# A change to a kernel

A Trainium2 kernel in Tile. Each change is traced through the code before it is run; then its result is given, and at the end why.

## The inputs

From the reference program:

~~~python
kernel_name = 'mk_sandwich_d1_jaxref_r4_25b501'
~~~

The reference program's inputs, by name, type and shape:

~~~text
L0_attn_hidden_states: float32 [16, 512, 256]
L0_attn_Wq: float32 [256, 256]
L0_attn_bq: float32 [256]
L0_attn_Wk: float32 [256, 256]
L0_attn_bk: float32 [256]
L0_attn_Wv: float32 [256, 256]
L0_attn_bv: float32 [256]
L0_ffn_ln_gamma: float32 [256]
L0_ffn_ln_beta: float32 [256]
L0_ffn_abel_w: float32 [256, 256]
L0_ffn_abel_b: float32 [256]
L0_ffn_moe_gate_w: float32 [256, 8]
L0_ffn_moe_gate_b: float32 [8]
L0_ffn_ew1: float32 [8, 256, 512]
L0_ffn_eb1: float32 [8, 512]
L0_ffn_ew2: float32 [8, 512, 256]
L0_ffn_eb2: float32 [8, 256]
L0_ffn_gens: float32 [3, 256, 256]
L0_ffn_gc_w: float32 [512, 1]
L0_ffn_gc_b: float32 [1]
~~~

## The kernel

This version passes the check below. Parts that the changes do not touch are left out, as marked.

~~~python
import math
from contextlib import ExitStack
import concourse.bass as bass
import concourse.tile as tile
from concourse import bass_isa, mybir
from concourse._compat import with_exitstack
from concourse.masks import make_identity
F32 = mybir.dt.float32
I32 = mybir.dt.int32
BF16 = mybir.dt.bfloat16
AF = mybir.ActivationFunctionType
ALU = mybir.AluOpType
AX = mybir.AxisListType
PSUM = bass.MemoryType.PSUM
P = 128
B, S, D = 16, 512, 256
H, HD, BLK = 16, 16, 64
NG = H // 4
E, HID = 8, 512
G = 256
PAGES = 2 * B * S // G + E - 1
ROW = D + 3
NOWHERE = 1 << 20
W = D + 1
NROT = 3
EPS = 1e-5
TAYLOR = 15
HALVINGS = 2
MOST_NORM = 8.0
MOST_HALVINGS = 100
BIG = 2.0**96
FAR = 2.0**80
ORDER = [1, 2, 0, 7, 3, 4, 5, 6]
MEET = [[(0, 320)], [(0, 512)], [(64, 448)], [(128, 256), (320, 512)]]
MET = [sum(hi - lo for lo, hi in runs) for runs in MEET]
PACKS = [
# ... lines 37 to 40 left out
BESIDE = ["pcpcc", "rpcceed", "ppcPpd", "rcpd", "cpcd", "cpPddd", "Pccrdd", "PccPcdd"]
BESIDE_BEFORE_LAST = [*BESIDE[:-1], "cccddc"]
BESIDE_LAST = ["eedcccc", "rcddc", "rc", "cccd", "ccccdddd", "rddcdd", "cr", ""]
LAST = "cllllrclrclrlrwwwwwwlllcwwllllcclwwwwllwlllcccccc" + 19 * "w" + 8 * "l"
EARLY_TURNS = 31
MOST = 68
KNOWN = 32
RUNS = [(0, 0, 1, 2), (1, 0, 0, 1), (1, 64, 7, 1), (2, 0, 3, 2), (3, 0, 5, 2)]
@with_exitstack
def kernel_body(ctx: ExitStack, tc: tile.TileContext, a: dict, out: bass.AP):
    nc = tc.nc
    x = a["x"]
    ENG = mybir.EngineType
    keep = ctx.enter_context(tc.tile_pool(name="keep", bufs=1))
    ident = keep.tile([P, P], F32, name="ident")
    make_identity(nc, ident)
    halves = keep.tile([P, 2, 4], F32, name="halves")
# ... lines 58 to 60 left out
    rot = keep.tile([P, 2, W], F32, name="rot")
    left = keep.tile([P, 1], I32, name="left")
    opened = keep.tile([P, 1], I32, name="opened")
    small_rows = keep.tile([P, NROT, 3, 2], F32, name="small_rows")
    sums = keep.tile([P, B * 4, H], F32, name="sums")
    spread = keep.tile([P, B, 2, 4], F32, name="spread")
    power = keep.tile([P, B, 2, 4], F32, name="power")
    above = keep.tile([P, B, 4], F32, name="above")
    whose = [
        keep.tile([1, n], I32, name=f"whose{i}")
        for i, n in enumerate((KNOWN, MOST - KNOWN, PAGES - MOST))
    ]
    gamma, beta = (keep.tile([P, 2], F32, name=n) for n in ("gamma", "beta"))
    gcw = [keep.tile([P, D], F32, name=f"gcw{i}") for i in range(2)]
    gcb = keep.tile([P, 1], F32, name="gcb")
    def constants():
        nc.sync.dma_start(gamma, a["gamma"])
        nc.sync.dma_start(beta, a["beta"])
        for i in range(2):
            nc.sync.dma_start(gcw[i], a["gcw"][i * D : (i + 1) * D].partition_broadcast(P))
        nc.sync.dma_start(gcb, a["gcb"].partition_broadcast(P))
    dram = ctx.enter_context(tc.tile_pool(name="dram", bufs=1, space=bass.MemoryType.DRAM))
    slots_d = dram.tile([PAGES * G, ROW], F32, name="slots_d")
    made_d = dram.tile([2 * B * S, W], F32, name="made_d")
    x1_d = dram.tile([B, P, 4, D], F32, name="x1_d")
    lin_d = dram.tile([B, P, 4, D], F32, name="lin_d")
    eb2r_d = dram.tile([E, W], F32, name="eb2r_d")
    stored = {}
    def scattered(key, inst, behind=None):
        tc.declare_no_dep(inst.ins, group=key, reason="no row is stored twice, or once it is read")
        tc.add_to_no_dep_group(key, inst.ins)
        stored.setdefault(key, []).append(inst.ins.name)
        if behind is not None:
            waits(inst, behind)
    def waits(inst, name):
        tc.add_manual_dep(
            inst.ins,
            name,
            mybir.DependencyInfo(mybir.DependencyClass.Sync, mybir.DependencyReason.DATA),
            reason="reads or overwrites what that stored",
        )
    def gathered(key, inst, until=None):
        for name in stored[key][:until]:
            waits(inst, name)
        tc.add_to_no_dep_group(key, inst.ins)
    def asked(slots, i):
        lo, hi = ((0, KNOWN), (KNOWN, MOST), (MOST, PAGES))[i]
        first = slots_d.bitcast(I32).rearrange("(n g) c -> n g c", g=G)[lo:hi, 0, D + 2]
        gathered(slots, nc.sync.dma_start(whose[i], first.unsqueeze(0)))
    def place(b, t, store=False, part=slice(0, 4)):
        for c, p0, blk, n in RUNS:
            if not part.start <= c < part.stop:
                continue
            here = t[p0 : p0 + n * BLK, c, :]
            there = (out if store else x)[b, blk * BLK : (blk + n) * BLK, :]
            nc.sync.dma_start(*((there, here) if store else (here, there)))
    def generators(rp):
        ga = rp.tile([P, NROT, 2, D], F32, name="ga")
        nc.sync.dma_start(ga, a["gens"].rearrange("g (k p) c -> p g k c", p=P))
        gt = rp.tile([P, NROT, 2, D], F32, name="gt")
        nc.sync.dma_start(gt, a["gens_t"].rearrange("g (k p) c -> p g k c", p=P))
        eb2t = rp.tile([P, 2, E], F32, name="eb2t")
        nc.sync.dma_start(eb2t, a["eb2_t"].rearrange("(k p) e -> p k e", p=P))
        return ga, gt, eb2t
    def unit(rp):
        eye = rp.tile([P, 2, D], F32, name="eye")
        nc.gpsimd.memset(eye, 0.0)
        for k in range(2):
            nc.gpsimd.tensor_copy(eye[:, k, k * P : (k + 1) * P], ident)
        return eye
    def halvings(rp, ga):
        rows = rp.tile([P, NROT, 2], F32, name="rowsums")
        nc.vector.tensor_reduce(rows, ga, AX.X, ALU.add, apply_absolute_value=True)
        rowmax = rp.tile([P, NROT], F32, name="rowmax")
        nc.vector.tensor_reduce(rowmax, rows, AX.X, ALU.max)
        norm = rp.tile([P, NROT], F32, name="norm")
        nc.gpsimd.partition_all_reduce(norm, rowmax, P, bass_isa.ReduceOp.max)
        expo = rp.tile([P, NROT], I32, name="expo")
# ... lines 139 to 141 left out
        more = rp.tile([P, NROT], I32, name="more")
# ... lines 143 to 145 left out
    def product(ps, lhs_t, rhs):
        for m in range(2):
            for k in range(2):
                nc.tensor.matmul(
                    ps[:, m, :],
                    lhs_t[:, k, m * P : (m + 1) * P],
                    rhs[:, k, :],
                    start=k == 0,
                    stop=k == 1,
                )
    def turned(rps, tag, x):
        ps = rps.tile([P, 2, D], F32, tag=tag, name="flip")
        for k in range(2):
            for m in range(2):
                nc.tensor.transpose(
                    ps[:, m, k * P : (k + 1) * P], x[:, k, m * P : (m + 1) * P], ident
                )
        return ps
    def rotated(rp, rps, tag, eb2t, ps, copy=nc.vector.tensor_copy):
        copy(rot[:, :, 0:D], ps)
        for k in range(2):
            junk = rp.tile([P, D], F32, name="junk")
# ... lines 168 to 171 left out
        ps = rps.tile([E, W], F32, tag=tag, name="eb2ps")
        for k in range(2):
            nc.tensor.matmul(ps, eb2t[:, k, :], rot[:, k, :], start=k == 0, stop=k == 1)
        eb2r = rp.tile([E, W], F32, name="eb2r")
        nc.vector.tensor_copy(eb2r, ps)
        nc.sync.dma_start(eb2r_d, eb2r)
    def rotations(rp, rps, tag, got, late):
        ga, gt, eb2t = got
        a2, a3, a3t, y = (rp.tile([P, 2, D], F32, name=n) for n in ("a2", "a3", "a3t", "y"))
        coef = [1.0 / math.factorial(n) for n in range(TAYLOR + 1)]
        def copy(dst, ps):
            (nc.scalar.copy if late else nc.vector.tensor_copy)(dst, ps)
        def multiplied(lhs_t, rhs):
            ps = rps.tile([P, 2, D], F32, tag=tag, name="power")
            product(ps, lhs_t, rhs)
            return ps
        def third(dst, n, x):
            nc.vector.tensor_scalar(dst, x, coef[n + 1], None, ALU.mult)
            nc.vector.scalar_tensor_tensor(dst, a2, coef[n + 2], dst, ALU.mult, ALU.add)
            for k in range(2):
                own = dst[:, k, k * P : (k + 1) * P]
                nc.vector.scalar_tensor_tensor(own, ident, coef[n], own, ALU.mult, ALU.add)
        def tested(g, i, x, most):
            rows = small_rows[:, g, i, :]
            nc.vector.tensor_reduce(rows, x, AX.X, ALU.add, apply_absolute_value=True)
            nc.vector.tensor_scalar(rows, rows, most, None, ALU.is_le)
# ... lines 198 to 242 left out
    def any_rotations():
        with tc.tile_pool(name="rots", bufs=1) as rp, tc.tile_pool(
            name="rotps", bufs=2, space=PSUM
        ) as rps:
# ... lines 247 to 249 left out
            expo = rp.tile([P, NROT], I32, name="scale_e")
            nc.vector.tensor_scalar(expo, more, -1.0, 127.0 - HALVINGS, ALU.mult, ALU.add)
            scale = rp.tile([P, NROT], I32, name="scale")
            nc.vector.tensor_scalar(scale, expo, 23, None, ALU.logical_shift_left)
            scale = scale.bitcast(F32)
            xx = rp.tile([P, NROT, 2, D], F32, name="xx")
            xt = rp.tile([P, NROT, 2, D], F32, name="xt")
# ... lines 257 to 262 left out
            for n in range(TAYLOR - 1, 0, -1):
                for g in range(NROT):
                    ps = rps.tile([P, 2, D], F32, tag="a", name="horner")
# ... lines 266 to 271 left out
            def square(g):
                ps = rps.tile([P, 2, D], F32, tag="a", name="sq")
                product(ps, xt[:, g], xx[:, g])
                ps_t = rps.tile([P, 2, D], F32, tag="b", name="sq_t")
                product(ps_t, xx[:, g], xt[:, g])
                nc.vector.tensor_copy(xx[:, g], ps)
                nc.scalar.copy(xt[:, g], ps_t)
# ... lines 279 to 285 left out
            ps = rps.tile([P, 2, D], F32, tag="a", name="r12")
            product(ps, xt[:, 1], xx[:, 2])
            nc.vector.tensor_copy(xx[:, 1], ps)
            ps = rps.tile([P, 2, D], F32, tag="a", name="r012")
# ... lines 290 to 292 left out
    def norms(pool, src, n):
        mv = pool.tile([P, 4, 2], F32, tag="mv", name="mv")
        for c in range(n):
            moments(pool, mv, src(c), c)
        return mv, deviations(pool, mv, n)
    def moments(pool, mv, src, c):
        st = pool.tile([P, 6], F32, tag="st", name="st")
        nc.vector.bn_stats(st, src)
        nc.vector.bn_aggr(mv[:, c, :], st)
    def deviations(pool, mv, n):
        rs = pool.tile([P, 4], F32, tag="rs", name="rs")
        nc.vector.tensor_scalar(rs[:, :n], mv[:, :n, 1], EPS, None, ALU.add)
        nc.gpsimd.tensor_tensor(rs[:, :n], rs[:, :n], neghalf[:, :n], ALU.pow)
        return rs
    def normed(dst, src, mv, rs, c):
        nc.vector.tensor_scalar(
            dst, src, mv[:, c, 0:1], rs[:, c : c + 1], ALU.subtract, ALU.mult
        )
    def flipped(pool, src, k):
        ps = pool.tile([P, 4, P], F32, tag="m", name="flip")
        for c in range(4):
            nc.tensor.transpose(ps[:, c, :], src[:, c, k * P : (k + 1) * P], ident)
        return ps.rearrange("p c t -> p (c t)")
    def met(c):
        at = 0
        for lo, hi in MEET[c]:
            yield slice(lo, hi), slice(at, at + hi - lo)
            at += hi - lo
    def attention(lowered, slots, ffn):
        att = ctx.enter_context(ExitStack())
        one = att.enter_context(tc.tile_pool(name="one", bufs=1))
        small = att.enter_context(tc.tile_pool(name="small", bufs=6))
        xp = att.enter_context(tc.tile_pool(name="xp", bufs=4))
        rt = att.enter_context(tc.tile_pool(name="route", bufs=1))
        ps_m = att.enter_context(tc.tile_pool(name="ps_m", bufs=3, space=PSUM))
        early = ctx.enter_context(ExitStack())
        right = {"side": "right"}
        first = early.enter_context(tc.tile_pool(name="first", bufs=1, **right))
        qk = early.enter_context(tc.tile_pool(name="qk", bufs=6, **right))
        pp = early.enter_context(tc.tile_pool(name="probs", bufs=8, **right))
        ps_s = early.enter_context(tc.tile_pool(name="ps_s", bufs=2, space=PSUM, **right))
        ps_o = early.enter_context(tc.tile_pool(name="ps_o", bufs=1, space=PSUM, **right))
        added = [first.tile([P, NG, S], F32, name=f"added_{n}") for n in "qk"]
        def weight(name, cols):
            t = first.tile([P, 2, cols], F32, name=name)
            nc.scalar.dma_start(t, a[name].rearrange("(k p) c -> p k c", p=P))
            return t
        def const(name, shape, src, queue=nc.scalar):
            t = one.tile(shape, F32, name=name)
            queue.dma_start(t, src)
            return t
        xs = {}
        def load(b):
            xs[b] = xp.tile([P, 4, D], F32, name="x")
            place(b, xs[b])
# ... lines 348 to 356 left out
        for name in ("row_q", "row_k"):
            row[name] = pp.tile([P, 2, S], F32, tag="p", name=name)
# ... lines 359 to 361 left out
        warm = one.tile([P, 1], F32, name="warm")
# ... lines 363 to 373 left out
        for i in range(2):
            v = first.tile([P, 4, H, 32], F32, name=f"vals{i}")
            vals.append(v)
        def blank(v):
            nc.gpsimd.memset(v, 0.0)
            nc.gpsimd.memset(v[:, :, :, HD : HD + 1], 1.0)
        def add_rows():
            for t, name, bias in zip(added, ("row_q", "row_k"), (bq, bk)):
                for g in range(NG):
                    own = bias[:, g : g + 1]
                    less = (own, ALU.add, ALU.subtract)
                    if name == "row_q" or lowered:
                        less = (None, ALU.add)
                    nc.vector.tensor_scalar(t[:, g, :], row[name][:, g % 2, :], own, *less)
        tops = []
        for i in range(4 if lowered else 0):
            t = one.tile([P, 4, P], F32, name=f"tops{i}")
# ... lines 391 to 393 left out
        def project(b):
            mv = small.tile([P, 4, 2], F32, tag="mv", name="mv")
# ... lines 396 to 401 left out
            h = one.tile([P, 4, D], F32, name="h")
# ... lines 403 to 405 left out
            ht = one.tile([P, 2, S], F32, name="ht")
# ... lines 407 to 409 left out
            hk = one.tile([P, 2, S], F32, name="hk")
            def queries_or_keys(u, i):
                kept, w, src = ((qs, wq, ht), (ks, wk, hk))[i]
                ps = ps_m.tile([P, S], F32, tag="m", name="proj")
# ... lines 414 to 421 left out
                for odd in range(2):
                    g = 2 * u + odd
                    t = qk.tile([P, S], F32, tag="qk"[i], name="qk")
# ... lines 425 to 428 left out
            def values(c):
                ps = ps_m.tile([P, D], F32, tag="m", name="projv")
# ... lines 431 to 462 left out
        def largest(b, g):
            q, k = qs[b, g], ks[b, g]
            top = tops[(b * NG + g) % 4]
            for c in range(4):
                for two_heads in range(2):
                    ps = ps_s.tile([P, 2, S], F32, tag="s", name="score")
# ... lines 469 to 483 left out
        def scores(b, g, pack):
            q, k = qs[b, g], ks[b, g]
            ps = [ps_s.tile([P, 2, S], F32, tag="s", name="score") for _ in range(2)]
# ... lines 487 to 496 left out
            for i in range(2):
                pr = pp.tile([P, 2, S], F32, tag="p", name="prob")
# ... lines 499 to 501 left out
        def weigh(b, g, pack, got):
            first, last = pack is PACKS[0], pack is PACKS[-1]
            if first:
                pos[0] = ps_o.tile([P, S], F32, tag="o", name="att")
# ... lines 506 to 515 left out
            if last:
                if g == 0:
                    outs[b] = one.tile([P, NG, S], F32, tag="outs", name="outs", bufs=2)
                nc.scalar.copy(outs[b][:, g, :], po)
        pos = {}
        def close(b):
            o = outs.pop(b)
            ctxs = one.tile([P, 4, D], F32, tag="passing", name="ctxs")
            mv = small.tile([P, 4, 2], F32, tag="mv", name="mv")
            for c in range(4):
                ps = ps_m.tile([P, H, 32], F32, tag="m", name="back")
# ... lines 527 to 532 left out
                rec = (
                    small.tile([P, H], F32, name="rec") if lowered else sums[:, 4 * b + c, :]
# ... lines 535 to 547 left out
            mv1 = small.tile([P, 4, 2], F32, tag="mv", name="mv")
# ... lines 549 to 571 left out
            rows = one.tile([P, 2, 4, ROW], F32, name="rows", bufs=2)
# ... lines 573 to 577 left out
            xn = one.tile([P, 2, S], F32, tag="passing", name="xn")
# ... lines 579 to 587 left out
            lin = one.tile([P, 4, D + E], F32, name="lin")
            for c in range(4):
                ps = ps_m.tile([P, D + E], F32, tag="m", name="abel")
# ... lines 591 to 617 left out
        before = one.tile([P, 2, P], BF16, name="before")
# ... lines 619 to 622 left out
        number = one.tile([P, 2, 4, E], F32, name="number")
# ... lines 624 to 629 left out
        empty = one.tile([P, ROW], F32, name="empty")
        nc.gpsimd.memset(empty, 0.0)
        nc.gpsimd.memset(empty.bitcast(I32)[:, D : D + 1], NOWHERE)
        count = one.tile([P, 5, E], F32, name="count")
        nc.vector.memset(count[:, 4, :], 0.0)
        filled = one.tile([P, E], F32, name="filled")
        nc.vector.memset(filled, 0.0)
        behind = one.tile([P, E], F32, name="behind")
        nc.vector.memset(behind, 0.0)
        def route(b, lg, rows):
            big = [P, 4, E, E]
            over = rt.tile(big, F32, name="over")
            ties = rt.tile(big, F32, name="ties")
# ... lines 643 to 657 left out
            rank = rt.tile([P, 4, E], F32, name="rank")
            nc.vector.tensor_reduce(rank, over, AX.X, ALU.add)
            chosen = rt.tile([P, 2, 4, E], F32, name="chosen")
            for r in range(2):
                nc.vector.tensor_scalar(chosen[:, r], rank, float(r), None, ALU.is_equal)
            either = rt.tile([P, 4, E], BF16, name="either")
            nc.vector.tensor_scalar(either, rank, 2.0, None, ALU.is_lt)
            which = rt.tile([P, 2, 4, E], F32, name="which")
# ... lines 666 to 671 left out
            first = rt.tile([P, 4], F32, name="top")
            nc.vector.tensor_reduce(first, lg, AX.X, ALU.max)
            work = rt.tile([P, 2, 4, E], F32, name="work")
            nc.vector.tensor_tensor(work[:, 0], chosen[:, 1], lg, ALU.mult)
            apart = rt.tile([P, 4], F32, name="apart")
# ... lines 677 to 683 left out
            whom = rt.tile([P, 2, 4], F32, name="whom")
# ... lines 685 to 694 left out
            ps = ps_m.tile([P, 2, 4, E], F32, tag="m", name="places")
# ... lines 696 to 709 left out
            place_ = rt.tile([P, 4, E], F32, name="place_")
            nc.vector.tensor_tensor(place_, ps[:, 0], count[:, 0:4, :], ALU.add)
            whole = rt.tile([P, E], I32, name="whole")
# ... lines 713 to 716 left out
            now = rt.tile([P, E], F32, name="now")
            nc.vector.tensor_copy(now, whole)
            used = rt.tile([P, 1], F32, name="used")
            nc.vector.tensor_reduce(used, filled, AX.X, ALU.add)
            more = rt.tile([P, E], F32, name="more")
            nc.vector.tensor_tensor(more, now, filled, ALU.subtract)
            earlier = rt.tile([P, E, E], F32, name="earlier")
# ... lines 724 to 727 left out
            ahead = rt.tile([P, E], F32, name="ahead")
# ... lines 729 to 732 left out
            step = rt.tile([P, E], F32, name="step")
# ... lines 734 to 736 left out
            edge = rt.tile([P, E], F32, name="edge")
            nc.vector.tensor_scalar(edge, filled, float(G), None, ALU.mult)
            wide = [P, 4, E]
            further = rt.tile(wide, F32, name="further")
# ... lines 741 to 746 left out
            nc.vector.tensor_tensor(
                place_, place_, behind.unsqueeze(1).to_broadcast(wide), ALU.add
            )
            nc.vector.tensor_tensor(place_, place_, further, ALU.add)
            both = [P, 2, 4, E]
            nc.vector.tensor_tensor(
                work, chosen, place_.unsqueeze(1).to_broadcast(both), ALU.mult
            )
            slot = rt.tile([P, 2, 4], F32, name="slot")
            nc.vector.tensor_reduce(slot, work, AX.X, ALU.add)
            slot_i = rt.tile([P, 2, 4], I32, name="slot_i")
# ... lines 758 to 772 left out
        for _ in range(3):
            next(ahead)
        add_rows()
        for _ in range(5):
            next(ahead)
        emptied = nc.sync.dma_start(
            slots_d.rearrange("(n p) c -> p n c", p=P),
            empty.unsqueeze(1).to_broadcast([P, PAGES * G // P, ROW]),
        ).ins.name
        if not lowered:
            nc.vector.tensor_scalar(gcb, gcb, 0.5, None, ALU.mult)
        packs = [(b, g, pack) for b in range(B) for g in range(NG) for pack in PACKS]
        ready = {}
        def prepare(n):
            if n < len(packs):
                b, g, pack = packs[n]
                if lowered and pack is PACKS[0]:
                    largest(b, g)
                ready[n] = scores(b, g, pack)
        none = iter(())
        beside = {"p": none, "P": project(1), "c": none, "d": none, "e": none, "r": turns}
        beside["p"] = ahead
        for n, pieces in enumerate(("ppppP", "pP", "pPPP")):
            prepare(n)
            for which in pieces:
                next(beside[which])
        for b in range(B):
            for rest in (beside["p"], beside["e"]):
                assert next(rest, None) is None
            beside["p"] = beside["P"]
            beside["P"] = project(b + 2) if b + 2 < B else none
            beside["e"] = beside["d"]
            beside["d"] = beside["c"]
            beside["c"] = close(b - 1) if b > 0 else none
            if 0 < b and b + 2 < B:
                load(b + 2)
            pieces = BESIDE
            if b + 2 >= B:
                pieces = BESIDE_LAST if b + 1 == B else BESIDE_BEFORE_LAST
            for g in range(NG):
                now = 3 * (b * NG + g)
                prepare(now + 3)
                for n in range(now, now + 3):
                    weigh(*packs[n], ready.pop(n))
                for half in range(2):
                    prepare(now + 4 + half)
                    for which in pieces[2 * g + half]:
                        if which == "r" and b + 1 < B:
                            if taken == EARLY_TURNS:
                                continue
                            taken += 1
                        next(beside[which], None)
                if b == KNOWN * G // (2 * S) + 2 and g == 0:
                    asked(slots, 0)
        for which in ("p", "d", "e"):
            assert next(beside[which], None) is None
        early.close()
        ready, beside["w"] = second_weights(ffn)
        beside["l"] = close(B - 1)
        late.append(True)
        for which in LAST:
            next(beside[which], None)
        for which in ("c", "l", "w", "r"):
            assert next(beside[which], None) is None
        in_order.close()
        att.close()
        return ready
    def second_weights(ffn):
        right = {"side": "right"}
        four = ffn.enter_context(tc.tile_pool(name="wfour", bufs=4, **right))
        one = ffn.enter_context(tc.tile_pool(name="wone", bufs=1, **right))
        ps_e = ffn.enter_context(tc.tile_pool(name="pw_e", bufs=4, space=PSUM, **right))
        w2t = {}
        def load(e):
            w2t[e] = four.tile([P, 2, HID], F32, tag="w2t", name="w2t")
            nc.sync.dma_start(w2t[e], a["ew2_t"][e].rearrange("(k p) c -> p k c", p=P))
        for e in range(4):
            load(e)
        w2 = one.tile([P, E, HID // P, W], F32, name="w2")
        eb2r = one.tile([P, E, W], F32, name="eb2r_b")
        def multiplied():
            for e in range(E):
                for m in range(HID // P):
                    ps = ps_e.tile([P, W], F32, tag="e", name="w2r")
# ... lines 857 to 870 left out
    def experts(slots, results, judged, ffn, ready):
        four, ps_e, w2, eb2r = ready
        one = ffn.enter_context(tc.tile_pool(name="wtests", bufs=1))
        two = ffn.enter_context(tc.tile_pool(name="wtwo", bufs=2))
        three = ffn.enter_context(tc.tile_pool(name="wthree", bufs=3))
        small = ffn.enter_context(tc.tile_pool(name="wsmall", bufs=8))
        ps_h = ffn.enter_context(tc.tile_pool(name="pw_h", bufs=2, space=PSUM))
        ps_t = ffn.enter_context(tc.tile_pool(name="pw_t", bufs=2, space=PSUM))
        def fetch(n):
            i = sum(n >= first for first in (KNOWN, MOST))
            at = n - (0, KNOWN, MOST)[i]
            e = nc.values_load(
                whose[i][0:1, at : at + 1],
                engines=[ENG.SP, ENG.PE, ENG.DVE],
                min_val=0,
                max_val=E - 1,
                skip_runtime_bounds_check_because="each is below E, or 0",
            )
            w1 = four.tile([P, 2 * HID + HID // P], F32, name="w1")
            nc.sync.dma_start(w1, a["w1"][bass.ds(e, 1)].rearrange("e p c -> p (e c)"))
            rows = two.tile([P, 2, ROW], F32, name="rows", bufs=7)
            gathered(
                slots,
                nc.sync.dma_start(
                    rows, slots_d[n * G : (n + 1) * G, :].rearrange("(j p) c -> p j c", p=P)
                ),
            )
            return e, w1, rows
        def flip(rows):
            ps = ps_t.tile([P, 2, 2, P], F32, name="flip")
            xn = two.tile([P, 2, G], F32, name="xn")
            for k in range(2):
                for j in range(2):
                    nc.tensor.transpose(
                        ps[:, k, j, :], rows[:, j, k * P : (k + 1) * P], ident
                    )
            for k in range(2):
                nc.scalar.activation(
                    xn[:, k, :],
                    ps[:, k].rearrange("p j t -> p (j t)"),
                    AF.Identity,
                    bias=beta[:, k : k + 1],
                    scale=gamma[:, k : k + 1],
                )
            return xn
        def hidden(w1, xn, h, half):
            pair = ps_h.tile([P, 2, G], F32, name="hid_ps")
            for m in range(2 * half, 2 * half + 2):
                for k in range(2):
                    nc.tensor.matmul(
                        pair[:, m % 2, :],
                        w1[:, k * HID + m * P : k * HID + (m + 1) * P],
                        xn[:, k, :],
                        start=k == 0,
                        stop=k == 1,
                    )
            for m in range(2 * half, 2 * half + 2):
                nc.scalar.activation(
                    h[:, m, :],
                    pair[:, m % 2, :],
                    AF.Gelu,
                    bias=w1[:, 2 * HID + m : 2 * HID + m + 1],
                )
        def result(e, rows, h, made, j):
            ps = ps_e.tile([P, W], F32, tag="e", name="eo")
            for m in range(HID // P):
                nc.tensor.matmul(
                    ps,
                    h[:, m, j * P : (j + 1) * P],
                    w2[:, bass.ds(e, 1), m, :].rearrange("p e d -> p (e d)"),
                    start=m == 0,
                    stop=m == HID // P - 1,
                )
            nc.vector.tensor_tensor(
                made[:, j, :],
                ps,
                eb2r[:, bass.ds(e, 1), :].rearrange("p e d -> p (e d)"),
                ALU.add,
            )
            nc.vector.tensor_scalar(
                made[:, j, :], made[:, j, :], rows[:, j, D + 1 : D + 2], None, ALU.mult
            )
            scatter = nc.gpsimd.indirect_dma_start(
                made_d,
                bass.IndirectOffsetOnAxis(rows.bitcast(I32)[:, j, D : D + 1], 0),
                made[:, j, :],
                None,
                bounds_check=2 * B * S - 1,
                oob_is_err=False,
            )
            scattered(results, scatter)
        def leave(b, until, parts):
            x1 = three.tile([P, 4, D], F32, name="x1")
            nc.sync.dma_start(x1, x1_d[b])
            abel = three.tile([P, 4, D], F32, name="abel")
            nc.sync.dma_start(abel, lin_d[b])
            yield
            gate = small.tile([P, 4], F32, name="gate")
            for half in range(2):
                cs = range(2 * half, 2 * half + 2)
                own = abel[:, 2 * half : 2 * half + 2, :]
                nc.scalar.activation(own, own, AF.Gelu)
                yield
                for c in cs:
                    junk = two.tile([P, D], F32, name="junk")
                    nc.vector.tensor_tensor_reduce(
                        junk, abel[:, c, :], gcw[0], 1.0, 0.0, ALU.mult, ALU.add, gate[:, c : c + 1]
                    )
            moe = two.tile([P, 2, 4, W], F32, name="moe")
            for part in parts:
                for r in range(2):
                    taken = nc.sync.dma_start(
                        moe[:, r, part],
                        made_d.rearrange("(r b c p) d -> r b p c d", r=2, b=B, p=P)[r, b][:, part],
                    )
                    gathered(results, taken, until[b])
            yield
            yield
            y = moe[:, 0]
            g = small.tile([P, 2, 4], F32, name="g")
            xi = two.tile([P, 4, D], F32, name="xi")
            mv = small.tile([P, 4, 2], F32, tag="mv", name="mv")
            rs = small.tile([P, 4], F32, tag="rs", name="rs")
            off = small.tile([P, 4], F32, name="off")
            for part in parts:
                nc.vector.tensor_tensor(y[:, part], y[:, part], moe[:, 1, part], ALU.add)
                nc.vector.tensor_tensor(gate[:, part], gate[:, part], y[:, part, D], ALU.add)
            yield
            for part in parts:
                nc.scalar.activation(g[:, 0, part], gate[:, part], AF.Tanh, bias=gcb, scale=0.5)
            for part in parts:
                for i, sign in ((1, -0.5), (0, 0.5)):
                    nc.vector.tensor_scalar(
                        g[:, i, part], g[:, 0, part], sign, 0.5, ALU.mult, ALU.add
                    )
                n = part.stop - part.start
                nc.vector.tensor_tensor(
                    g[:, :, part],
                    g[:, :, part],
                    power[:, b, 1, part].unsqueeze(1).to_broadcast([P, 2, n]),
                    ALU.mult,
                )
                for c in range(part.start, part.stop):
                    for i, (t, to) in enumerate(((y, x1), (abel, xi))):
                        nc.vector.scalar_tensor_tensor(
                            xi[:, c, :],
                            t[:, c, 0:D],
                            g[:, i, c : c + 1],
                            to[:, c, :],
                            ALU.mult,
                            ALU.add,
                        )
                    moments(small, mv, xi[:, c, :], c)
                    if c in (0, 2):
                        yield
                nc.vector.scalar_tensor_tensor(
                    rs[:, part], spread[:, b, 1, part], EPS, mv[:, part, 1], ALU.mult, ALU.add
                )
                nc.gpsimd.tensor_tensor(rs[:, part], rs[:, part], neghalf[:, part], ALU.pow)
            yield
            for part in parts:
                nc.vector.scalar_tensor_tensor(
                    off[:, part], mv[:, part, 0], -1.0, rs[:, part], ALU.mult, ALU.mult
                )
                nc.vector.tensor_tensor(off[:, part], off[:, part], above[:, b, part], ALU.add)
                for c in range(part.start, part.stop):
                    nc.scalar.activation(
                        xi[:, c, :],
                        xi[:, c, :],
                        AF.Identity,
                        bias=off[:, c : c + 1],
                        scale=rs[:, c : c + 1],
                    )
                    if c == 1:
                        yield
            yield
            for part in parts:
                nc.vector.tensor_tensor(x1[:, part], x1[:, part], xi[:, part], ALU.add)
                place(b, x1, store=True, part=part)
            yield
        def sane(least, i):
            flat = sums.rearrange("p c h -> p (c h)")
            n = B * H
            flat = flat[:, i * n : (i + 1) * n]
            fine = two.tile([P, n], F32, name="fine")
            nc.vector.tensor_scalar(fine, flat, 1 / FAR, None, ALU.is_ge)
            nc.vector.scalar_tensor_tensor(fine, flat, FAR, fine, ALU.is_le, ALU.mult)
            nc.vector.tensor_reduce(least[:, i : i + 1], fine, AX.X, ALU.min)
        def judge(least):
            some = one.tile([P, 1], F32, name="some")
            nc.vector.tensor_reduce(some, least, AX.X, ALU.min)
            few = one.tile([P, 1], F32, name="few")
            nc.vector.tensor_reduce(few, small_rows.rearrange("p g i k -> p (g i k)"), AX.X, ALU.min)
            nc.vector.tensor_tensor(some, some, few, ALU.min)
            nc.vector.tensor_scalar(some, some, 0.5, None, ALU.is_lt)
            most = one.tile([P, 1], F32, name="most")
            nc.gpsimd.partition_all_reduce(most, some, P, bass_isa.ReduceOp.max)
            nc.vector.tensor_scalar(left, most, 0.5, None, ALU.is_gt)
        last = [min((b + 1) * 2 * S // G + E - 2, MOST - 1) for b in range(B)]
        early = 2
        whole, by_two = [slice(0, 4)], [slice(0, 2), slice(2, 4)]
        until = {}
        least = one.tile([P, 4], F32, name="least")
        in_order = {ENG.PE, ENG.DVE, ENG.Activation, ENG.Pool}
        more = nc.values_load(opened[0:1, 0:1], min_val=0, max_val=PAGES)
        with tc.If(more > MOST), tc.manual_schedule(engines=in_order):
            asked(slots, 2)
            for n in range(MOST, PAGES):
                e, w1, rows = fetch(n)
                xn = flip(rows)
                h = two.tile([P, HID // P, G], F32, name="hid")
                made = four.tile([P, 2, W], F32, name="made")
                for half in range(2):
                    hidden(w1, xn, h, half)
                for half in range(2):
                    result(e, rows, h, made, half)
        with tc.manual_schedule(engines=in_order):
            fetched = [fetch(n) for n in range(3)]
            xns = [flip(fetched[n][2]) for n in range(2)]
            h = two.tile([P, HID // P, G], F32, name="hid")
            for half in range(2):
                hidden(fetched[0][1], xns[0], h, half)
            leaving = []
            for n in range(MOST):
                if n + 3 < MOST:
                    fetched.append(fetch(n + 3))
                if n == KNOWN // 2:
                    asked(slots, 1)
                if n + early in last:
                    b = last.index(n + early)
                    leaving.append(leave(b, until, whole if b + 1 < B else by_two))
                if n + 2 < MOST:
                    xns.append(flip(fetched[n + 2][2]))
                e, _, rows = fetched[n]
                made = four.tile([P, 2, W], F32, name="made")
                later = two.tile([P, HID // P, G], F32, name="hid")
                for half in range(2):
                    if n + 1 < MOST:
                        hidden(fetched[n + 1][1], xns[n + 1], later, half)
                    result(e, rows, h, made, half)
                    if half == 0:
                        for batch in leaving:
                            next(batch, None)
                        for b in {MOST - 1: (B - 3, B - 2)}.get(n, (B - 3,) * (n + 4 >= MOST)):
                            next(leaving[b])
                h = later
                if n in last:
                    until[last.index(n)] = len(stored[results])
                if judged and n < 4:
                    sane(least, n)
                elif judged and n == 4:
                    judge(least)
            next(leaving[-1])
            for batch in leaving:
                for _ in batch:
                    pass
    def layer(lowered, slots, results):
        with ExitStack() as ffn:
            ready = attention(lowered, slots, ffn)
            experts(slots, results, not lowered, ffn, ready)
# ... lines 1131 to 1135 left out
def _laid_out(i):
# ... lines 1137 to 1139 left out
    def paired(w):
        w = w.reshape(*w.shape[:-1], NG // 2, 2, 4, HD)
        return np.swapaxes(w, -3, -2).reshape(*w.shape[:-4], D)
    def apart(b):
        wide = np.zeros((NG // 2, 2, 4, 2, HD), t)
        for odd in range(2):
            wide[:, odd, :, odd] = b.reshape(NG // 2, 2, 4, HD)[:, odd]
        return wide.reshape(NG, P).T
# ... lines 1148 to 1150 left out
    for odd in range(2):
        owns[:, odd, :, odd] = 1.0
        row_k[:, 1 - odd, 0, odd] = -1.0
        for n in range(8):
            meets = {0, 7, n} | ({n - 1, n + 1} & set(range(8)))
            met = np.isin(block, list(range(8) if n in (0, 7) else meets))
            row_q[:, 1 - odd, 1 + n, odd] = block == n
            row_k[:, 1 - odd, 1 + n, odd] = np.where(met, 0.0, -BIG)
    lower = np.broadcast_to(np.tril(np.ones((E, E), t), -1).reshape(-1), (P, 4, E * E))
    def cols(v):
        return v.reshape(-1, P).T
    got = {
# ... lines 1163 to 1187 left out
        "gcw": f["L0_ffn_gc_w"].reshape(-1),
        "gcb": f["L0_ffn_gc_b"],
        "lower": lower,
    }
    return {n: np.ascontiguousarray(v) for n, v in got.items()}
def kernel(**inputs):
# ... lines 1194 to 1197 left out
    for name, v in _laid_out(inputs).items():
        arrays[f"in_{name}"] = v
        args[name] = nc.dram_tensor(
            f"in_{name}", v.shape, mybir.dt.from_np(v.dtype), kind="ExternalInput"
        ).ap()
    out = nc.dram_tensor("out_x", (B, S, D), F32, kind="ExternalOutput").ap()
# ... lines 1204 to 1207 left out
~~~

## The check

Each version is built for the chip and then run in the instruction-level simulator with its race detector on. The run must end, and the outputs must be finite and agree with the reference within bounds. A version can fail by a data race, a semaphore race, a deadlock, NaN or inf, wrong values, a read of memory that it has not written, or a refusal by the build. The simulator fills memory that was never written with NaN and refuses most reads of bytes that still belong to an earlier tile. Tile gives a tile its slot at its first write; tiles of one tag take their slots in the order in which the code first writes them, while other ready work may be reordered; a deadlock over slots is found when the kernel is built. The race detector takes semaphore waits and drains, with what follows from them, as order. Queue order serves between TensorE's matmuls and transposes, except in the row-tile case below; on another engine it does not order a compute instruction's write after an earlier compute instruction's read, whatever the distance. It also counts as data races, when nothing orders them, two engines on one PSUM bank and 32-partition quadrant, reads included; two matmuls from different row tiles of one tiling mode into one bank and quadrant; and two Pool instructions in which different Q7 cores both read or both write the same 16 partitions, the cores being counted from each operand's start partition. A wait on an engine's compute instruction covers its earlier compute instructions. Most reads of SBUF or PSUM bytes last written under another tensor's name are refused, padding included.

## Change 1, to the kernel above

~~~diff
--- before.py
+++ after.py
@@ -959,23 +959,31 @@
                 oob_is_err=False,
             )
             scattered(results, scatter)
-        def leave(b, until, parts):
+        def leave(b, until):
             x1 = three.tile([P, 4, D], F32, name="x1")
             nc.sync.dma_start(x1, x1_d[b])
             abel = three.tile([P, 4, D], F32, name="abel")
             nc.sync.dma_start(abel, lin_d[b])
             yield
             gate = small.tile([P, 4], F32, name="gate")
+            back = power[:, b, 1]
             for half in range(2):
-                cs = range(2 * half, 2 * half + 2)
                 own = abel[:, 2 * half : 2 * half + 2, :]
                 nc.scalar.activation(own, own, AF.Gelu)
                 yield
-                for c in cs:
+                for c in range(2 * half, 2 * half + 2):
                     junk = two.tile([P, D], F32, name="junk")
                     nc.vector.tensor_tensor_reduce(
                         junk, abel[:, c, :], gcw[0], 1.0, 0.0, ALU.mult, ALU.add, gate[:, c : c + 1]
                     )
+            xi = two.tile([P, 4, D], F32, name="xi")
+            for c in range(4):
+                nc.vector.scalar_tensor_tensor(
+                    xi[:, c, :], abel[:, c, :], back[:, c : c + 1], x1[:, c, :], ALU.mult, ALU.add
+                )
+            yield
+            whole, by_two = [slice(0, 4)], [slice(0, 2), slice(2, 4)]
+            parts = whole if b + 1 < B else by_two
             moe = two.tile([P, 2, 4, W], F32, name="moe")
             for part in parts:
                 for r in range(2):
@@ -987,67 +995,89 @@
             yield
             yield
             y = moe[:, 0]
-            g = small.tile([P, 2, 4], F32, name="g")
-            xi = two.tile([P, 4, D], F32, name="xi")
+            g = small.tile([P, 4], F32, name="g")
             mv = small.tile([P, 4, 2], F32, tag="mv", name="mv")
             rs = small.tile([P, 4], F32, tag="rs", name="rs")
             off = small.tile([P, 4], F32, name="off")
-            for part in parts:
+            def gates(part):
                 nc.vector.tensor_tensor(y[:, part], y[:, part], moe[:, 1, part], ALU.add)
                 nc.vector.tensor_tensor(gate[:, part], gate[:, part], y[:, part, D], ALU.add)
-            yield
-            for part in parts:
-                nc.scalar.activation(g[:, 0, part], gate[:, part], AF.Tanh, bias=gcb, scale=0.5)
-            for part in parts:
-                for i, sign in ((1, -0.5), (0, 0.5)):
-                    nc.vector.tensor_scalar(
-                        g[:, i, part], g[:, 0, part], sign, 0.5, ALU.mult, ALU.add
-                    )
-                n = part.stop - part.start
+                nc.scalar.activation(g[:, part], gate[:, part], AF.Tanh, bias=gcb, scale=0.5)
+            def other(part):
                 nc.vector.tensor_tensor(
-                    g[:, :, part],
-                    g[:, :, part],
-                    power[:, b, 1, part].unsqueeze(1).to_broadcast([P, 2, n]),
-                    ALU.mult,
-                )
-                for c in range(part.start, part.stop):
-                    for i, (t, to) in enumerate(((y, x1), (abel, xi))):
-                        nc.vector.scalar_tensor_tensor(
-                            xi[:, c, :],
-                            t[:, c, 0:D],
-                            g[:, i, c : c + 1],
-                            to[:, c, :],
-                            ALU.mult,
-                            ALU.add,
-                        )
-                    moments(small, mv, xi[:, c, :], c)
-                    if c in (0, 2):
-                        yield
+                    y[:, part, 0:D], y[:, part, 0:D], abel[:, part], ALU.subtract
+                )
+                nc.vector.tensor_scalar(g[:, part], g[:, part], 0.5, 0.5, ALU.mult, ALU.add)
+                nc.vector.tensor_tensor(g[:, part], g[:, part], back[:, part], ALU.mult)
+            def mixed(c):
+                nc.vector.scalar_tensor_tensor(
+                    xi[:, c, :], y[:, c, 0:D], g[:, c : c + 1], xi[:, c, :], ALU.mult, ALU.add
+                )
+                moments(small, mv, xi[:, c, :], c)
+            def scales(part):
                 nc.vector.scalar_tensor_tensor(
                     rs[:, part], spread[:, b, 1, part], EPS, mv[:, part, 1], ALU.mult, ALU.add
                 )
                 nc.gpsimd.tensor_tensor(rs[:, part], rs[:, part], neghalf[:, part], ALU.pow)
-            yield
-            for part in parts:
+            def shifts(part):
                 nc.vector.scalar_tensor_tensor(
                     off[:, part], mv[:, part, 0], -1.0, rs[:, part], ALU.mult, ALU.mult
                 )
                 nc.vector.tensor_tensor(off[:, part], off[:, part], above[:, b, part], ALU.add)
-                for c in range(part.start, part.stop):
-                    nc.scalar.activation(
-                        xi[:, c, :],
-                        xi[:, c, :],
-                        AF.Identity,
-                        bias=off[:, c : c + 1],
-                        scale=rs[:, c : c + 1],
-                    )
-                    if c == 1:
-                        yield
-            yield
-            for part in parts:
+            def normed_mix(c):
+                nc.scalar.activation(
+                    xi[:, c, :],
+                    xi[:, c, :],
+                    AF.Identity,
+                    bias=off[:, c : c + 1],
+                    scale=rs[:, c : c + 1],
+                )
+            def stored_sum(part):
                 nc.vector.tensor_tensor(x1[:, part], x1[:, part], xi[:, part], ALU.add)
                 place(b, x1, store=True, part=part)
-            yield
+            if b + 1 < B:
+                part = parts[0]
+                gates(part)
+                yield
+                other(part)
+                mixed(0)
+                yield
+                mixed(1)
+                mixed(2)
+                yield
+                mixed(3)
+                scales(part)
+                yield
+                shifts(part)
+                normed_mix(0)
+                normed_mix(1)
+                yield
+                normed_mix(2)
+                normed_mix(3)
+                yield
+                stored_sum(part)
+                yield
+            else:
+                first, second = parts
+                gates(first)
+                other(first)
+                mixed(0)
+                mixed(1)
+                scales(first)
+                gates(second)
+                other(second)
+                shifts(first)
+                normed_mix(0)
+                normed_mix(1)
+                mixed(2)
+                mixed(3)
+                scales(second)
+                stored_sum(first)
+                shifts(second)
+                normed_mix(2)
+                normed_mix(3)
+                stored_sum(second)
+                yield
         def sane(least, i):
             flat = sums.rearrange("p c h -> p (c h)")
             n = B * H
@@ -1067,8 +1097,9 @@
             nc.gpsimd.partition_all_reduce(most, some, P, bass_isa.ReduceOp.max)
             nc.vector.tensor_scalar(left, most, 0.5, None, ALU.is_gt)
         last = [min((b + 1) * 2 * S // G + E - 2, MOST - 1) for b in range(B)]
-        early = 2
-        whole, by_two = [slice(0, 4)], [slice(0, 2), slice(2, 4)]
+        paces = [{k: 1 for k in range(-3, 2)}, {}]
+        paces[0].update({2: 3, 3: 2, 4: 2})
+        paces[1].update({4: 1})
         until = {}
         least = one.tile([P, 4], F32, name="least")
         in_order = {ENG.PE, ENG.DVE, ENG.Activation, ENG.Pool}
@@ -1090,15 +1121,19 @@
             h = two.tile([P, HID // P, G], F32, name="hid")
             for half in range(2):
                 hidden(fetched[0][1], xns[0], h, half)
-            leaving = []
+            leaving = {}
+            def go_on(n, half):
+                for b in leaving:
+                    for _ in range(paces[half].get(n - last[b], 0)):
+                        next(leaving[b])
             for n in range(MOST):
                 if n + 3 < MOST:
                     fetched.append(fetch(n + 3))
                 if n == KNOWN // 2:
                     asked(slots, 1)
-                if n + early in last:
-                    b = last.index(n + early)
-                    leaving.append(leave(b, until, whole if b + 1 < B else by_two))
+                if n + 3 in last:
+                    b = last.index(n + 3)
+                    leaving[b] = leave(b, until)
                 if n + 2 < MOST:
                     xns.append(flip(fetched[n + 2][2]))
                 e, _, rows = fetched[n]
@@ -1108,11 +1143,8 @@
                     if n + 1 < MOST:
                         hidden(fetched[n + 1][1], xns[n + 1], later, half)
                     result(e, rows, h, made, half)
-                    if half == 0:
-                        for batch in leaving:
-                            next(batch, None)
-                        for b in {MOST - 1: (B - 3, B - 2)}.get(n, (B - 3,) * (n + 4 >= MOST)):
-                            next(leaving[b])
+                    if n + 1 < MOST:
+                        go_on(n, half)
                 h = later
                 if n in last:
                     until[last.index(n)] = len(stored[results])
@@ -1120,9 +1152,10 @@
                     sane(least, n)
                 elif judged and n == 4:
                     judge(least)
-            next(leaving[-1])
-            for batch in leaving:
-                for _ in batch:
+            go_on(MOST - 1, 0)
+            next(leaving[B - 1])
+            for b in range(B):
+                for _ in leaving[b]:
                     pass
     def layer(lowered, slots, results):
         with ExitStack() as ffn:
~~~

### Trace

**Step 1. The diff in order.**
- `leave(b, until)` loses `parts`. `back = power[:, b, 1]` becomes a view of shape [P,4].
- `xi` (pool `two`, 2 slots) is now first written before the `moe` load, as abel·back + x1 for c = 0..3. A yield follows, and `whole`/`by_two` become local.
- `g` shrinks from [P,2,4] to [P,4] (pool `small`, 8 slots).
- The tail is split into `gates`, `other`, `mixed`, `scales`, `shifts`, `normed_mix` and `stored_sum`, with one order for b < 15 and another for b = 15.
- `early`, `whole` and `by_two` in `experts` are replaced by `paces`.
- `leaving` becomes a dict. `go_on` drives it, creation moves to `n + 3 in last`, and the ending changes.

No PSUM bank, matmul or hand-made semaphore is touched.

**Step 2. Does the algebra hold?** Let t be the tanh and p be `back`. The old code formed x1 + y·p(0.5t+0.5) + abel·p(0.5−0.5t).

The new code first sets xi = abel·p + x1. `other` then makes y−abel and g = p(0.5t+0.5), and `mixed` adds (y−abel)·g. The coefficient of abel is p − p(0.5t+0.5) = p(0.5−0.5t), so the two agree up to rounding.

Column D of y must enter the gate as the sum of both results. `gates` adds `moe[:, 1, part]` over all W columns, then reads `y[:, part, D]`. `other` subtracts only in `0:D`, and runs later. Values agree.

**Step 3. Is abel in its final state when xi is formed?** Both halves pass `nc.scalar.activation(own, own, AF.Gelu)` before the second loop's end, and the four xi instructions come after it. The reductions into `gate` read the same activated abel. Nothing writes abel later. x1 is still the loaded value until `stored_sum`, which adds xi once, as before. Tile tracks the ScalarE write against the VectorE read.

**Step 4. Yields for b < 15.** The calls to next do this:
- 1: loads.
- 2 and 3: the Gelus, with the first reductions inside 3.
- 4: the last reductions and xi.
- 5: moe loads.
- 6: nothing.
- 7: `gates`.
- 8: `other`, `mixed(0)`.
- 9: `mixed(1)`, `mixed(2)`.
- 10: `mixed(3)`, `scales`.
- 11: `shifts` and two norms.
- 12: two norms.
- 13: `stored_sum`.

`paces` gives 1 for each of k = −3..1 (five), 3 at k=2, 2 at k=3, 2 at k=4, and one more at k=4 on the second half. The total is 5+3+2+2+1 = 13. Since `next` is called with no default, a fourteenth call would raise; there is none.

**Step 5. First and middle trips.** `last` is min(4(b+1)+6, 67), so last[0] = 10. The generator for b=0 is created at n=7, before `go_on(7, 0)` looks it up, and k=−3 calls it in that trip.

The moe load is call 5, at k=1, n=11. It reads `until[0]`, which was set at the end of n=10 by `until[last.index(n)] = len(stored[results])`. The key therefore exists, and the load waits on every scatter through page 10.

For b=7, last is 38. It starts at 35, loads moe at 39 and finishes in the second half of 42. The same relation holds.

**Step 6. The end.** last[13]=62, last[14]=66, last[15]=67. Batch 13 reaches k=4 at n=66, where `n + 1 < MOST` still holds for both halves, so it is complete. Batch 14 is created at 63 and makes call 4 at n=66. Batch 15 is created at 64 and makes call 3 at n=66.

At n=67 the loop makes no call, but it sets `until[15]`. Then `go_on(67, 0)` gives batch 14 k=1 (moe; `until[14]` exists since n=66) and batch 15 k=0 (call 4). `next(leaving[B - 1])` is its call 5, the two-part moe load. The final loop drains 14, then 15. All sixteen keys exist, and drained generators end quietly in a `for`.

**Step 7. Could a slot wait close a cycle?** Take the tags that live longest:
- `x1` and `abel`, 3 slots: batch 15 loads at n=64 and needs batch 12's slot. Batch 12 has last 58, and its store is at n=62.
- `xi`, 2 slots: batch 14 writes at n=66 and needs batch 12's slot, finished. Batch 15 writes after the loop and needs 13's, whose `stored_sum` is in the second half of n=66.
- `moe`, 2 slots: batch 15 needs 13's, last read by `mixed(3)` at n=65.
- Mid-run, b+2 writes xi at last[b]+8 while b ends at last[b]+4.

`gate`, `g`, `mv`, `rs`, `off` and `st` have 8 slots. Every release precedes its claimant in code order, and the four compute engines keep that order under `manual_schedule(engines=in_order)`. No cycle forms.

**Step 8. Can the in-order engines wait on one another?** The tanh on ScalarE waits for `gates` on VectorE, which waits for moe, which waits for scatters on Pool. Those scatters are written by n = last[b], and `gates` is in code at last[b]+2. The pow on Pool waits for `scales` just before it, and `shifts` waits for the pow. Every edge runs backwards in code.

**Step 9. Batch 15's two parts.** `mixed(0)`, `mixed(1)` and `scales(first)` fill columns 0:2 of `mv` and `rs`. `shifts(first)` and the norms read only those. `mixed(2)`, `mixed(3)` and `scales(second)` fill 2:4 before `shifts(second)`. `stored_sum(first)` follows `normed_mix(0)` and `normed_mix(1)`. No column is read before it is written, so no NaN is picked up.

**Step 10. Order and operands.** In-place y, g and xi use the same view for input and output, so overlap is exact. The Trainium skill says that a `[P,1]` statistic read by the next VectorE op without a wait is stale. That pattern occurs across engines and on VectorE itself (g into `mixed`), and Tile inserts the semaphores from its access history.

`back[:, c : c + 1]` is a float32 [P,1] pointer scalar in SBUF on the same start partition as its tensors. `back` reads the same bytes of `power` as the removed line did; the writer is in `close`, whose lines are left out. GpSimd's only instruction here is the pow on SBUF, unchanged.

**Step 11. DRAM order.** The `made_d` reads keep `gathered(results, taken, until[b])`. Batch b's rows lie on pages no later than last[b], or for batch 15, where `last` is clamped, perhaps also on the pages from `MOST` up, whose scatters `tc.If(more > MOST)` traces earlier; `last` and the page allocation are unaltered. x1_d and lin_d loads start one page earlier, after attention has traced its stores, and Tile tracks those tiles.

**Step 12. Names.** `parts`, `whole` and `by_two` are bound inside `leave`; the only caller passes `leave(b, until)`. `early` has no remaining use in `experts`. The helpers take `part` as their own argument. Space does not grow.

**Step 13. Weighing.** Nothing found fails. The riskiest new access is the early first write of `xi` into its two-slot tag, at the crowded end where batches 13, 14 and 15 are alive. Batch 13's `stored_sum` in the second half of n=66, before `go_on(MOST - 1, 0)`, closes it. The forecast is a pass.

Verdict before the run: it passes the check (chance of passing: 90 in 100).

### Result

The version passed the check.

## Why change 1 passed

A near version deadlocked:

~~~text
DeadlockException: Deadlock detected!
Tile xi_13747 (needed by I-13799, InstTensorScalarPtr from kernel.py::980) is waiting for a slot of tag 'xi' (without tag= or offset=, a tile's tag is its name) of pool 'wtwo' (bufs=2); all of that tag's slots are held by xi_13400, xi_13675.
If the tiles on a line above must be live at the same time, raise bufs= for their tag or give some of them another tag.
  line 1236, in kernel: with tile.TileContext(nc) as tc:
~~~

From that version to this one:

~~~diff
--- before.py
+++ after.py
@@ -967,5 +967,4 @@
             yield
             gate = small.tile([P, 4], F32, name="gate")
-            xi = two.tile([P, 4, D], F32, name="xi")
             back = power[:, b, 1]
             for half in range(2):
@@ -978,7 +977,9 @@
                         junk, abel[:, c, :], gcw[0], 1.0, 0.0, ALU.mult, ALU.add, gate[:, c : c + 1]
                     )
-                    nc.vector.scalar_tensor_tensor(
-                        xi[:, c, :], abel[:, c, :], back[:, c : c + 1], x1[:, c, :], ALU.mult, ALU.add
-                    )
+            xi = two.tile([P, 4, D], F32, name="xi")
+            for c in range(4):
+                nc.vector.scalar_tensor_tensor(
+                    xi[:, c, :], abel[:, c, :], back[:, c : c + 1], x1[:, c, :], ALU.mult, ALU.add
+                )
             yield
             whole, by_two = [slice(0, 4)], [slice(0, 2), slice(2, 4)]
~~~

The tightest place is `xi`, with `two` opened at `bufs=2`, while batches 13, 14 and 15 overlap. With `paces`, batch 13 (`last` 62) makes calls 11 and 12 in the first half of n=66, and reaches `stored_sum`, its last use of `xi`, in the second half. Batch 15 (`last` 67) makes call 3 in that first half and call 4 only in `go_on(MOST - 1, 0)`.

Here `for c in range(4):` with the `xi` write stands after both Gelu halves, so the first write falls in call 4. It comes after batch 13's `stored_sum`, and a slot is free.

The near version wrote `xi` inside the half loop, so columns 0 and 1 fell in call 3. At n=66 batch 15 then needed a third slot, while `stored_sum` of batch 13 came later on the same in-order VectorE stream. Likely `xi_13400` and `xi_13675` are batches 13 and 14 and `xi_13747` is batch 15; the message gives no batch numbers.

The deciding rule, from the check's statement and the message, is that a slot is taken at first write and `bufs=2` allows two. The VectorE order comes from `tc.manual_schedule(engines=in_order)`. The near version gives no program, so nothing would reach a chip.

The trace in hindsight. Step 7 decided it: batch 15 "writes after the loop and needs 13's, whose `stored_sum` is in the second half of n=66" is right, and the near version's message confirms that this tag was the binding one.

One slip, in step 8: "`gates` is in code at last[b]+2" does not hold for batches 14 and 15. That would be n=68 and 69, beyond the last trip 67; their `gates` comes in the final drain. It is still later than the scatters, so the conclusion stands.

The recounted 13 calls, the `last` values and the `moe` slots agree with the code. Step 10 rests on `close`, whose lines are left out, for the writer of `power`; the pass settles that for the simulator.

To carry over. When a generator's work is moved between yields, recompute for each tag the call in which a tile of it is first written and the calls in which its earlier holders are last used, and check that fewer than `bufs` of them are still to be used at that write. Do this at the crowded tail too, where `last` is clamped and batches come closer together.
